# Ordering of the Pool engine's lower-half context split against its neighbouring instructions in the attention phase

A Trainium2 kernel in raw Bass, reviewed for correctness before it was run.

## The reference

~~~python
import numpy as np
import jax
import jax.numpy as jnp
def _softmax(x, axis=-1):
    return jax.nn.softmax(x, axis=axis)
def _gelu(x):
    return jax.nn.gelu(x, approximate=True)
def _silu(x):
    return jax.nn.silu(x)
def _sigmoid(x):
    return jax.nn.sigmoid(x)
def _layernorm(x, axis=-1, eps=1e-05):
    m = jnp.mean(x, axis=axis, keepdims=True)
    v = jnp.var(x, axis=axis, keepdims=True)
    return (x - m) / jnp.sqrt(v + eps)
def _scatter_add(tgt, idx, src, axis=0):
    return tgt.at[idx].add(src)
def _segment_sum(src, seg, n):
    return jax.ops.segment_sum(src, seg, n)
kernel_name = 'mk_perceiver_d1_seqx_r4_bc1ea7'
def setup_inputs(seed: int=0):
    np.random.seed(seed)
    _w = jnp.asarray
    def _rec_inputs():
        import jax
        import jax.numpy as jnp
        _rk = jax.random.key(seed)
        x = 7.22e-05 + 1 * jax.random.normal(jax.random.fold_in(_rk, 1), (32, 64, 256), jnp.float32)
        _lenS = 64 - jax.random.randint(jax.random.fold_in(_rk, 7), (32,), 0, max(1, 64 // 4) + 1, jnp.int32)
        _lenS2 = 1601 - jax.random.randint(jax.random.fold_in(_rk, 8), (32,), 0, max(1, 1601 // 4) + 1, jnp.int32)
        _ctx_768P = jax.random.normal(jax.random.fold_in(_rk, 11), (32, 16, 192), jnp.float32)
        _ctx_768c = jax.random.dirichlet(jax.random.fold_in(_rk, 511), 0.3 * jnp.ones((16,), jnp.float32), (32, 1601))
        _ctx_768t = jnp.einsum('bsk,bkd->bsd', _ctx_768c, _ctx_768P)
        _ctx_768t = _ctx_768t * jax.lax.rsqrt(jnp.mean(jnp.square(_ctx_768t)) + 1e-12) * 0.953939
        ctx_768 = -7.36909e-05 + 0.999899 * (_ctx_768t + 0.3 * jax.random.normal(jax.random.fold_in(_rk, 611), (32, 1601, 192), jnp.float32))
        return (x, ctx_768)
    x, ctx_768 = _rec_inputs()
    def _L0_xattn_setup():
        import jax, jax.numpy as jnp
        import numpy as np
        NUM_HEADS = 16
        HEAD_DIM = 64
        INNER = NUM_HEADS * HEAD_DIM
        QUERY_DIM = 256
        CONTEXT_DIM = 192
        SCALE = HEAD_DIM ** (-0.5)
        key = jax.random.key(seed)
        ks = jax.random.split(key, 6)
        B, NQ, NKV = (8, 256, 512)
        query = jax.random.normal(ks[0], (B, NQ, QUERY_DIM), dtype=jnp.float32)
        context = jax.random.normal(ks[1], (B, NKV, CONTEXT_DIM), dtype=jnp.float32)
        w_q = jax.random.normal(ks[2], (QUERY_DIM, INNER), dtype=jnp.float32) * QUERY_DIM ** (-0.5)
        w_kv = jax.random.normal(ks[3], (CONTEXT_DIM, 2 * INNER), dtype=jnp.float32) * CONTEXT_DIM ** (-0.5)
        w_out = jax.random.normal(ks[4], (INNER, QUERY_DIM), dtype=jnp.float32) * INNER ** (-0.5)
        b_out = jax.random.normal(ks[5], (QUERY_DIM,), dtype=jnp.float32) * 0.01
        return {'query': query, 'context': context, 'w_q': w_q, 'w_kv': w_kv, 'w_out': w_out, 'b_out': b_out}
    _L0_xattn_all = _L0_xattn_setup()
    _L0_xattn_in = {k: v for k, v in _L0_xattn_all.items() if k in ('w_q', 'w_kv', 'w_out', 'b_out')}
    del _L0_xattn_all
    def _L0_attn_setup():
        import jax, jax.numpy as jnp
        import numpy as np
        H = 256
        B = 8
        T = 512
        key = jax.random.key(seed)
        ks = jax.random.split(key, 12)
        s = 1.0 / np.sqrt(H)
        return {'x': jax.random.normal(ks[0], (B, T, H), dtype=jnp.float32), 'time_decay': jax.random.normal(ks[1], (H,), dtype=jnp.float32) * 0.1, 'time_first': jax.random.normal(ks[2], (H,), dtype=jnp.float32) * 0.1, 'time_mix_key': jax.random.uniform(ks[3], (1, 1, H), dtype=jnp.float32), 'time_mix_value': jax.random.uniform(ks[4], (1, 1, H), dtype=jnp.float32), 'time_mix_receptance': jax.random.uniform(ks[5], (1, 1, H), dtype=jnp.float32), 'Wk': jax.random.normal(ks[6], (H, H), dtype=jnp.float32) * s, 'Wv': jax.random.normal(ks[7], (H, H), dtype=jnp.float32) * s, 'Wr': jax.random.normal(ks[8], (H, H), dtype=jnp.float32) * s, 'Wo': jax.random.normal(ks[9], (H, H), dtype=jnp.float32) * s, 'bo': jax.random.normal(ks[10], (H,), dtype=jnp.float32) * 0.01}
    _L0_attn_all = _L0_attn_setup()
    _L0_attn_in = {k: v for k, v in _L0_attn_all.items() if k in ('time_decay', 'time_first', 'time_mix_key', 'time_mix_value', 'time_mix_receptance', 'Wk', 'Wv', 'Wr', 'Wo', 'bo')}
    del _L0_attn_all
    def _L0_ffn_setup():
        import jax, jax.numpy as jnp
        import numpy as np
        B, S, D = (4, 512, 256)
        N_EXPERTS, EXPERT_SIZE = (16, 64)
        WIDTH = N_EXPERTS * EXPERT_SIZE
        key = jax.random.key(seed)
        k_x, k_w1, k_w2, k_g = jax.random.split(key, 4)
        x = jax.random.normal(k_x, (B, S, D), dtype=jnp.float32)
        w1 = jax.random.normal(k_w1, (D, WIDTH), dtype=jnp.float32) / np.sqrt(D).astype(np.float32)
        b1 = jnp.zeros((WIDTH,), dtype=jnp.float32)
        w2 = jax.random.normal(k_w2, (WIDTH, D), dtype=jnp.float32) / np.sqrt(WIDTH).astype(np.float32)
        b2 = jnp.zeros((D,), dtype=jnp.float32)
        return {'x': x, 'w1': w1, 'b1': b1, 'w2': w2, 'b2': b2}
    _L0_ffn_all = _L0_ffn_setup()
    _L0_ffn_in = {k: v for k, v in _L0_ffn_all.items() if k in ('w1', 'b1', 'w2', 'b2')}
    del _L0_ffn_all
    return {'x': x, 'ctx_768': ctx_768, 'L0_xattn_w_q': _L0_xattn_in['w_q'], 'L0_xattn_w_kv': _L0_xattn_in['w_kv'], 'L0_xattn_w_out': _L0_xattn_in['w_out'], 'L0_xattn_b_out': _L0_xattn_in['b_out'], 'L0_attn_time_decay': _L0_attn_in['time_decay'], 'L0_attn_time_first': _L0_attn_in['time_first'], 'L0_attn_time_mix_key': _L0_attn_in['time_mix_key'], 'L0_attn_time_mix_value': _L0_attn_in['time_mix_value'], 'L0_attn_time_mix_receptance': _L0_attn_in['time_mix_receptance'], 'L0_attn_Wk': _L0_attn_in['Wk'], 'L0_attn_Wv': _L0_attn_in['Wv'], 'L0_attn_Wr': _L0_attn_in['Wr'], 'L0_attn_Wo': _L0_attn_in['Wo'], 'L0_attn_bo': _L0_attn_in['bo'], 'L0_ffn_w1': _L0_ffn_in['w1'], 'L0_ffn_b1': _L0_ffn_in['b1'], 'L0_ffn_w2': _L0_ffn_in['w2'], 'L0_ffn_b2': _L0_ffn_in['b2']}
def reference(x, ctx_768, L0_xattn_w_q, L0_xattn_w_kv, L0_xattn_w_out, L0_xattn_b_out, L0_attn_time_decay, L0_attn_time_first, L0_attn_time_mix_key, L0_attn_time_mix_value, L0_attn_time_mix_receptance, L0_attn_Wk, L0_attn_Wv, L0_attn_Wr, L0_attn_Wo, L0_attn_bo, L0_ffn_w1, L0_ffn_b1, L0_ffn_w2, L0_ffn_b2):
    import jax
    import jax.numpy as jnp
    def _L0_xattn_ref(query, context, w_q, w_kv, w_out, b_out):
        import jax, jax.numpy as jnp
        import numpy as np
        NUM_HEADS = 16
        HEAD_DIM = 64
        INNER = NUM_HEADS * HEAD_DIM
        QUERY_DIM = 256
        CONTEXT_DIM = 192
        SCALE = HEAD_DIM ** (-0.5)
        B, NQ, _ = query.shape
        NKV = context.shape[1]
        q = query @ w_q
        kv = context @ w_kv
        k, v = jnp.split(kv, 2, axis=-1)
        q = q.reshape(B, NQ, NUM_HEADS, HEAD_DIM).transpose(0, 2, 1, 3)
        k = k.reshape(B, NKV, NUM_HEADS, HEAD_DIM).transpose(0, 2, 1, 3)
        v = v.reshape(B, NKV, NUM_HEADS, HEAD_DIM).transpose(0, 2, 1, 3)
        scores = jnp.einsum('bhqd,bhkd->bhqk', q, k) * SCALE
        attn = jax.nn.softmax(scores, axis=-1)
        out = jnp.einsum('bhqk,bhkd->bhqd', attn, v)
        out = out.transpose(0, 2, 1, 3).reshape(B, NQ, INNER)
        return out @ w_out + b_out
    def _L0_attn_ref(x, time_decay, time_first, time_mix_key, time_mix_value, time_mix_receptance, Wk, Wv, Wr, Wo, bo):
        import jax, jax.numpy as jnp
        import numpy as np
        H = 256
        B = 8
        T = 512
        shifted = jnp.pad(x, ((0, 0), (1, 0), (0, 0)))[:, :-1]
        k_in = x * time_mix_key + shifted * (1.0 - time_mix_key)
        v_in = x * time_mix_value + shifted * (1.0 - time_mix_value)
        r_in = x * time_mix_receptance + shifted * (1.0 - time_mix_receptance)
        k = jnp.einsum('bth,oh->bto', k_in, Wk)
        v = jnp.einsum('bth,oh->bto', v_in, Wv)
        r = jax.nn.sigmoid(jnp.einsum('bth,oh->bto', r_in, Wr))
        td = jnp.exp(-jnp.exp(time_decay))
        def step(carry, kv):
            num, den = carry
            k_t, v_t = kv
            e = jnp.exp(time_first + k_t)
            out_t = (num + e * v_t) / (den + e)
            ek = jnp.exp(k_t)
            return ((td * num + ek * v_t, td * den + ek), out_t)
        init = (jnp.zeros((x.shape[0], x.shape[2]), x.dtype), jnp.zeros((x.shape[0], x.shape[2]), x.dtype))
        _, wkv = jax.lax.scan(step, init, (k.transpose(1, 0, 2), v.transpose(1, 0, 2)))
        wkv = wkv.transpose(1, 0, 2)
        return jnp.einsum('bth,oh->bto', r * wkv, Wo) + bo
    def _L0_ffn_ref(x, w1, b1, w2, b2):
        import jax, jax.numpy as jnp
        import numpy as np
        B, S, D = (4, 512, 256)
        N_EXPERTS, EXPERT_SIZE = (16, 64)
        WIDTH = N_EXPERTS * EXPERT_SIZE
        h = jax.nn.relu(jnp.einsum('bsd,dw->bsw', x, w1) + b1)
        return jnp.einsum('bsw,wd->bsd', h, w2) + b2
    x = x + _L0_xattn_ref(_layernorm(x, axis=-1), ctx_768, L0_xattn_w_q, L0_xattn_w_kv, L0_xattn_w_out, L0_xattn_b_out)
    x = x + _L0_attn_ref(_layernorm(x, axis=-1), L0_attn_time_decay, L0_attn_time_first, L0_attn_time_mix_key, L0_attn_time_mix_value, L0_attn_time_mix_receptance, L0_attn_Wk, L0_attn_Wv, L0_attn_Wr, L0_attn_Wo, L0_attn_bo)
    x = x + _L0_ffn_ref(_layernorm(x, axis=-1), L0_ffn_w1, L0_ffn_b1, L0_ffn_w2, L0_ffn_b2)
    return x
_drawn_inputs = setup_inputs
def setup_inputs(seed=0):
    import zlib
    import numpy as np
    out = dict(_drawn_inputs(seed))
    spreads = {'L0_ffn_b1': (0.0, 0.1), 'L0_ffn_b2': (0.0, 0.1)}
    factors = {'L0_xattn_b_out': 5.668,
     'L0_attn_time_decay': 5.774,
     'L0_attn_time_first': 7.222,
     'L0_attn_bo': 6.587}
    for name, (base, spread) in spreads.items():
        noise = np.random.default_rng([zlib.crc32(name.encode()), seed]).standard_normal(out[name].shape)
        drawn = base * np.exp(spread * noise) if base else spread * noise
        out[name] = jnp.asarray(drawn.astype(out[name].dtype))
    for name, factor in factors.items():
        out[name] = (out[name] * factor).astype(out[name].dtype)
    return out
~~~

## The kernel before

This version failed with a data race:

~~~text
RaceCondition: Serialization hazard (Pool instruction with Q7 core 4 reading SBUF partitions 64-79 then Pool instruction with Q7 core 0 reading SBUF partitions 64-79): the earlier instruction is Pool instruction #25 and engine Pool is only synchronized with Pool instructions through #22 when the current instruction issues; two Q7 cores both reading, or both writing, the same 16 SBUF partitions at the same time can corrupt data and hang the Pool engine (seen on trn2 hardware). Make the Pool engine wait for the earlier instruction's completion before it issues the current one.
Earlier instruction:
I-2133 :  PL TensorTensor wait:S[p2_pt_hi_done]>=6 out=[dt.float32r@p2_pt_lo_set+896:[[1664, 128], [1, 768]]] in=[dt.float32@p2_landed_set+3552:[[6656, 128], [32, 6], [416, 4], [1, 32]], dt.float32@p2_pt_hi_set+896:[[1664, 128], [1, 768]]] op=AluOpType.subtract  update:S[p2_pt_lo_done]++1
Current instruction:
I-2135 :  PL TensorTensor wait:S[p2_ct_b_hi_done]>=3 out=[dt.float32r@p2_ct_hi1_set+206658:[[3204, 64], [1, 802]]] in=[dt.float32@p2_stage_set+131072:[[2048, 64], [1, 802]], dt.float32@p2_ct_hi1_set+206658:[[3204, 64], [1, 802]]] op=AluOpType.subtract  update:S[p2_ct_b_done]++1
~~~

Parts that the change does not touch are left out, as marked.

~~~python
import numpy as np
import concourse.bass as bass
from concourse import mybir
from contextlib import ExitStack
F32 = mybir.dt.float32
F32R = mybir.dt.float32r
ALU = mybir.AluOpType
ACT = mybir.ActivationFunctionType
AX = mybir.AxisListType
P = 128
NB, NQ, DM = 32, 64, 256
NKV, DC = 1601, 192
NH, DH = 16, 64
INNER = NH * DH
HQ = NH * NQ
TOK = NB * NQ
TT = TOK // P
DCB = DC - P
SCALE = DH ** -0.5
EPS = 1e-5
def bits(ap):
    return ap.bitcast(F32)
def identity(nc, pool, ident, ident_done):
    nc.gpsimd.memset(ident[:, :], 0.0).then_inc(ident_done, 1)
    pool.wait_ge(ident_done, 1)
    nc.gpsimd.affine_select(out=ident[:, :], in_=ident[:, :], compare_op=ALU.not_equal, fill=1.0,
                            base=0, pattern=[[-1, P]], channel_multiplier=1).then_inc(ident_done, 1)
def project_queries(nc, x, w_q, wkT, qk_dram):
    KB = DM // P
    NC, CT = 4, TOK // 4
    CB = CT // NQ
    HP = NH // 2
    NSTG = 4
    PPB = HP // NSTG
    with ExitStack() as ctx:
        sb = lambda name, shape, dt=F32: ctx.enter_context(nc.sbuf_tensor("p1_" + name, shape, dt))
        pb = lambda name, shape: ctx.enter_context(nc.psum_tensor("p1_" + name, shape, F32))
        sem = lambda name: ctx.enter_context(nc.semaphore("p1_" + name))
# ... lines 39 to 63 left out
        NT = NC * KB
        AHEAD = KB
# ... lines 66 to 81 left out
        @block.gpsimd
        def _(pool):
            identity(nc, pool, ident, ident_done)
            pool.wait_ge(wq_hi_done, 1)
            nc.gpsimd.tensor_tensor(wq_lo[:, :, :], wq[:, :, :], bits(wq_hi[:, :, :]), ALU.subtract).then_inc(wq_lo_done, 1)
            pool.wait_ge(wk_hi_done, 1)
            nc.gpsimd.tensor_tensor(wks_lo[:, :, :], wks[:, :, :], bits(wks_hi[:, :, :]), ALU.subtract).then_inc(wk_lo_done, 1)
        def evacuate(eng, scalar, c, j, first):
# ... lines 90 to 213 left out
                    last.then_inc(qk_ready, 1)
            def chunk(c, first, last):
                for j in range(HP):
                    if first and j + AHEAD < NT:
                        transposes(j + AHEAD)
                    if j + 1 < HP:
                        q_pair(c, j + 1, first)
                    elif not last:
                        q_pair(c + 1, 0, False)
                    qk_pair(c, j, first)
            for n in range(AHEAD):
                transposes(n)
            q_pair(0, 0, True)
            chunk(0, True, False)
            with pe.Fori(1, NC - 1) as c:
                chunk(c, False, False)
            chunk(NC - 1, False, True)
def newton_rstd(nc, dve, std, std_done):
    nc.vector.reciprocal(std[:, 2, :], std[:, 1, :]).then_inc(std_done, 1)
    dve.wait_ge(std_done, 2)
    nc.vector.tensor_tensor(std[:, 2, :], std[:, 2, :], std[:, 0, :], ALU.mult).then_inc(std_done, 1)
    dve.wait_ge(std_done, 3)
    nc.vector.tensor_tensor(std[:, 1, :], std[:, 1, :], std[:, 2, :], ALU.add).then_inc(std_done, 1)
    dve.wait_ge(std_done, 4)
    nc.vector.reciprocal(std[:, 2, :], std[:, 1, :]).then_inc(std_done, 1)
    dve.wait_ge(std_done, 5)
    nc.vector.tensor_scalar(std[:, 3, :], std[:, 2, :], 2.0, None, ALU.mult).then_inc(std_done, 1)
    dve.wait_ge(std_done, 6)
def attend(nc, ctx_in, ctxT_in, qk_dram, o_dram):
    G, R = 4, 32
    KT = -(-NKV // P)
    GK = KT * R
    PW = G * GK
    LG = (NKV - (G - 1) * GK) // R
    SB = HQ // P
    STEPS = SB * NB
    SPB = 2
    SPP = SPB * SB
    PPB = SB // 2
    LAG = 4
    OB = DC // R
    CW = NKV + NKV % 2
    CHALF = [(0, 802), (802, CW)]
    EDGE = (CW - 2 * 512) // 4 * 2
    CHUNKS = [(0, EDGE), (EDGE, EDGE + 512), (EDGE + 512, EDGE + 1024), (EDGE + 1024, CW)]
    S0 = 512 - EDGE
    MID = EDGE + 512
    THALF = [(0, 7), (7, KT)]
    MOVES = 16 * G * G
    with ExitStack() as ctx:
        sb = lambda name, shape, dt=F32: ctx.enter_context(nc.sbuf_tensor("p2_" + name, shape, dt))
        pb = lambda name, shape: ctx.enter_context(nc.psum_tensor("p2_" + name, shape, F32))
        sem = lambda name: ctx.enter_context(nc.semaphore("p2_" + name))
        raw = sb("raw", [P, KT, DC])
        stage = sb("stage", [P, 2 * HQ])
        nat = [sb(f"nat{i}", [P, KT, 2 * DC], F32R) for i in range(2)]
        ct_hi = [sb(f"ct_hi{i}", [P, 2, CW], F32R) for i in range(2)]
        ct_lo = [sb(f"ct_lo{i}", [P, CW], F32R) for i in range(2)]
        q_hi = [sb(f"q_hi{i}", [P, 2, HQ], F32R) for i in range(2)]
        q_lo = [sb(f"q_lo{i}", [P, 2, HQ], F32R) for i in range(2)]
        prob = sb("prob", [P, PW])
        turned = sb("turned", [P, 4, PW])
        landed = sb("landed", [P, 4, G, KT, R])
        pt_hi, pt_lo = sb("pt_hi", [P, KT, G, R], F32R), sb("pt_lo", [P, KT, G, R], F32R)
        part, o_q = sb("part", [P, DC]), sb("o_q", [P, DC])
        o_t = sb("o_t", [P, OB, SB, R])
        halfmax, negmax = sb("halfmax", [P, 2, 2]), sb("negmax", [P, 2])
        rowsum, rowtot, rinv = sb("rowsum", [P, 2, 2]), sb("rowtot", [P, 2]), sb("rinv", [P, SB])
        scores = pb("scores", [P, 2048])
        acc = [pb(f"acc{i}", [P, 512]) for i in range(2)]
        raw_in, ct_a_in, ct_b_in, qk_in = sem("raw_in"), sem("ct_a_in"), sem("ct_b_in"), sem("qk_in")
        padded = sem("padded")
        ct_a_hi_done, ct_a_done = sem("ct_a_hi_done"), sem("ct_a_done")
        ct_b_hi_done, ct_b_done = sem("ct_b_hi_done"), sem("ct_b_done")
        q_hi_done, q_done = sem("q_hi_done"), sem("q_done")
        nat_hi_done, nat_done = sem("nat_hi_done"), sem("nat_done")
        left_ready, scores_ready = sem("left_ready"), sem("scores_ready")
        halfmax_done, max_done = sem("halfmax_done"), sem("max_done")
        exp_left, exp_done = sem("exp_left"), sem("exp_done")
        rowtot_done, rinv_done = sem("rowtot_done"), sem("rinv_done")
        turned_done = sem("turned_done")
        moved = [sem("moved0"), sem("moved1")]
        pt_hi_done, pt_lo_done = sem("pt_hi_done"), sem("pt_lo_done")
        acc_ready, part_done, acc_read, o_done = sem("acc_ready"), sem("part_done"), sem("acc_read"), sem("o_done")
        stored = [sem("stored0"), sem("stored1")]
        block = ctx.enter_context(nc.Block())
        first_a = turned[:, 0, 0:CW]
        first_q = turned[:, 1:3, :].rearrange("p s n -> p (s n)")[:, 0:2 * HQ].rearrange("p (k n) -> p k n", n=HQ)
        first_b = turned[:, 3, 0:CW]
        stage_q = stage[:, :].rearrange("p (k n) -> p k n", n=HQ)
        by_step = lambda t: t.rearrange("p (i s x) -> p s i x", s=SB, x=R)
        stepped = lambda t: t.rearrange("p (s i x) -> p s i x", i=G, x=R)
        by_tile = lambda slot, t0, t1: landed[:, slot, :, t0:t1, :].rearrange("p i t x -> p t i x")
        def passes(eng, body):
            body(0, True, False)
            with eng.Fori(1, NB // SPB - 1) as r:
                body(r, False, False)
            body(NB // SPB - 1, False, True)
        @block.sync
        def _(sp):
            def load_raw(n):
                src = ctx_in[bass.ds(n, 1), :, :].rearrange("a k c -> (a k) c")
                for g in range(G):
                    tiles = KT if g < G - 1 else LG
                    rows = src[g * GK:g * GK + tiles * R, :].rearrange("(t x) c -> x t c", x=R)
                    sp.dma_start(raw[g * R:(g + 1) * R, 0:tiles, :], rows).then_inc(raw_in, 16)
                tail = (G - 1) * GK + LG * R
                sp.dma_start(raw[(G - 1) * R:(G - 1) * R + NKV - tail, LG, :], src[tail:NKV, :]).then_inc(raw_in, 16)
            def load_ct_a(n, dst=stage):
                src = ctxT_in[bass.ds(n, 1), :, :].rearrange("a c k -> (a c) k")
                sp.dma_start(dst[:, 0:NKV], src[0:P, :]).then_inc(ct_a_in, 16)
            def load_ct_b(n, dst=stage):
                src = ctxT_in[bass.ds(n, 1), :, :].rearrange("a c k -> (a c) k")
                sp.dma_start(dst[0:DCB, 0:NKV], src[P:DC, :]).then_inc(ct_b_in, 16)
                sp.dma_start(dst[DCB:P, 0:NKV], src[P:DC, :]).then_inc(ct_b_in, 16)
            def load_qk(n, dst=stage_q):
                src = qk_dram[bass.ds(n, 1), :, :].rearrange("a c n -> (a c) n")
                sp.dma_start(dst[:, 0, :], src[0:P, :]).then_inc(qk_in, 16)
                sp.dma_start(dst[0:DCB, 1, :], src[P:DC, :]).then_inc(qk_in, 16)
                sp.dma_start(dst[DCB:P, 1, :], src[P:DC, :]).then_inc(qk_in, 16)
            def move(m, par, fresh):
                sp.wait_ge(turned_done, m * 2 + 2)
                if not fresh:
                    sp.wait_ge(pt_lo_done, m * 4 - 4)
                slots = slice(2 * par, 2 * par + 2)
                for i in range(G):
                    for g in range(G):
                        dst = landed[g * R:(g + 1) * R, slots, i, :, :].rearrange("p s t x -> p s (t x)")
                        sp.dma_start(dst, turned[i * R:(i + 1) * R, slots, g * GK:(g + 1) * GK]).then_inc(moved[par], 16)
            def store(b, half):
                sp.wait_ge(o_done, b * SB + (half + 1) * (SB // 2))
                w = SB // 2
                dst = o_dram[bass.ds(b, 1), :, :].rearrange("a (k x) (i n) -> i x (a k) n", x=R, i=G)
                for i in range(G):
                    src = o_t[i * R:(i + 1) * R, :, half * w:(half + 1) * w, :].rearrange("p k s x -> p k (s x)")
                    sp.dma_start(dst[i, :, :, half * w * R:(half + 1) * w * R], src).then_inc(stored[half], 16)
            def body(r, first, last):
                for u in range(SPB):
                    n = r * SPB + u
                    begins, ends = first and u == 0, last and u == SPB - 1
                    if not begins and not ends:
                        sp.wait_ge(ct_b_done, n * 2 + 2)
                        load_ct_a(n + 1)
                    if not begins:
                        move(n * PPB - 1, 1, False)
                        store(n - 1, 0)
                    if not ends:
                        sp.wait_ge(ct_a_done, n * 2 + 4)
                        load_qk(n + 1)
                    move(n * PPB, 0, begins)
                    if not ends:
                        sp.wait_ge(nat_done, n * 2 + 2)
                        load_raw(n + 1)
                    move(n * PPB + 1, 1, begins)
                    if not begins:
                        store(n - 1, 1)
                    if not ends:
                        sp.wait_ge(q_done, n * 2 + 4)
                        load_ct_b(n + 1)
                    move(n * PPB + 2, 0, False)
            sp.wait_ge(padded, 5)
            load_ct_a(0, first_a)
            load_qk(0, first_q)
            load_ct_b(0, first_b)
            load_raw(0)
            sp.wait_ge(ct_a_hi_done, 2)
            load_ct_a(1)
            passes(sp, body)
            move(NB * PPB - 1, 1, False)
            store(NB - 1, 0)
            store(NB - 1, 1)
            for s in stored:
                sp.wait_ge(s, 16 * G * NB)
        @block.gpsimd
        def _(pool):
            nc.gpsimd.memset(first_a[:, NKV:CW], 0.0).then_inc(padded, 1)
            nc.gpsimd.memset(first_b[:, NKV:CW], 0.0).then_inc(padded, 1)
            nc.gpsimd.memset(stage[:, NKV:CW], 0.0).then_inc(padded, 1)
            nc.gpsimd.memset(prob[:, NKV:PW], 0.0).then_inc(padded, 1)
            pool.wait_ge(padded, 4)
            nc.gpsimd.memset(raw[(G - 1) * R:P, :, :], 0.0).then_inc(padded, 1)
            pool.wait_ge(padded, 5)
            def low(p, slot):
                for h, (t0, t1) in enumerate(THALF):
                    pool.wait_ge(pt_hi_done, p * 2 + (h + 1))
                    nc.gpsimd.tensor_tensor(pt_lo[:, t0:t1, :, :], by_tile(slot, t0, t1), bits(pt_hi[:, t0:t1, :, :]),
                                            ALU.subtract).then_inc(pt_lo_done, 1)
            def prepare(n, u, par, ends):
                if u in (0, 1) and not ends:
                    lo, hi = CHALF[u]
                    pool.wait_ge(ct_a_hi_done, n * 2 + (3 + u))
                    nc.gpsimd.tensor_tensor(ct_lo[1 - par][:, lo:hi], stage[:, lo:hi], bits(ct_hi[1 - par][:, 0, lo:hi]),
                                            ALU.subtract).then_inc(ct_a_done, 1)
                if u in (3, 4) and not ends:
                    pool.wait_ge(q_hi_done, n * 2 + u)
                    nc.gpsimd.tensor_tensor(stepped(q_lo[1 - par][:, u - 3, :]), by_step(stage_q[:, u - 3, :]),
                                            bits(stepped(q_hi[1 - par][:, u - 3, :])), ALU.subtract).then_inc(q_done, 1)
                if u in (6, 7) and not ends:
                    lo, hi = CHALF[u - 6]
                    pool.wait_ge(ct_b_hi_done, n * 2 + (u - 3))
                    dst = ct_hi[1 - par][DCB:P, 1, lo:hi]
                    nc.gpsimd.tensor_tensor(dst, stage[DCB:P, lo:hi], bits(dst), ALU.subtract).then_inc(ct_b_done, 1)
            def prepare_nat(n, h, par):
                t0, t1 = THALF[h]
                x = nat[par]
                pool.wait_ge(nat_hi_done, n * 2 + (h + 1))
                nc.gpsimd.tensor_tensor(x[:, t0:t1, DC:2 * DC], raw[:, t0:t1, :], bits(x[:, t0:t1, 0:DC]),
                                        ALU.subtract).then_inc(nat_done, 1)
            def body(r, first, last):
                for j in range(SPP):
                    u, n, par = j % SB, r * SPB + j // SB, j // SB
                    begins, ends = first and j < SB, last and j >= SB
                    if not (first and j < LAG):
                        low(r * SPP + (j - LAG), j % 4)
                    prepare(n, u, par, ends)
                    if u == 2 and not begins:
                        prepare_nat(n, 1, par)
                    if u == 5 and not ends:
                        prepare_nat(n + 1, 0, 1 - par)
            passes(pool, body)
            for j in range(LAG):
                low(STEPS + j - LAG, j % 4)
        @block.scalar
        def _(act):
            def half_out(p, ring, par, fresh):
                act.wait_ge(acc_ready, p + 1)
                act.wait_ge(rinv_done, p + 1)
                if not fresh:
                    act.wait_ge(acc_read, p)
                nc.scalar.activation(part[:, :], acc[par][:, DC:2 * DC], ACT.Copy, scale=rinv[:, ring:ring + 1]).then_inc(part_done, 1)
            def high(p, count, slot, fresh):
                act.wait_ge(moved[slot // 2], count)
                if not fresh:
                    act.wait_ge(acc_ready, p)
                for t0, t1 in THALF:
                    nc.scalar.activation(pt_hi[:, t0:t1, :, :], by_tile(slot, t0, t1), ACT.Copy).then_inc(pt_hi_done, 1)
            def prepare(n, u, par, ends):
                if u in (0, 1) and not ends:
                    lo, hi = CHALF[u]
                    act.wait_ge(ct_a_in, n * 16 + 32)
                    nc.scalar.activation(ct_hi[1 - par][:, 0, lo:hi], stage[:, lo:hi], ACT.Copy).then_inc(ct_a_hi_done, 1)
                if u in (3, 4) and not ends:
                    act.wait_ge(qk_in, n * 48 + 96)
                    nc.scalar.activation(stepped(q_hi[1 - par][:, u - 3, :]), by_step(stage_q[:, u - 3, :]), ACT.Copy).then_inc(q_hi_done, 1)
                if u in (6, 7) and not ends:
                    lo, hi = CHALF[u - 6]
                    act.wait_ge(ct_b_in, n * 32 + 64)
                    nc.scalar.activation(ct_hi[1 - par][:, 1, lo:hi], stage[:, lo:hi], ACT.Copy).then_inc(ct_b_hi_done, 1)
            def prepare_nat(n, h, par, fresh):
                t0, t1 = THALF[h]
                act.wait_ge(raw_in, n * 80 + 80)
                if not fresh:
                    act.wait_ge(acc_ready, n * SB - SB)
                nc.scalar.activation(nat[par][:, t0:t1, 0:DC], raw[:, t0:t1, :], ACT.Copy).then_inc(nat_hi_done, 1)
            def step(r, j, first):
                s, par = r * SPP + j, j % 2
                act.wait_ge(max_done, s + 1)
                if not (first and j == 0):
                    act.wait_ge(turned_done, s)
                for h, (lo, hi, done) in enumerate(((0, MID, exp_left), (MID, NKV, exp_done))):
                    nc.scalar.activation(prob[:, lo:hi], scores[:, S0 + lo:S0 + hi], ACT.Exp, bias=negmax[:, par:par + 1],
                                         accum_out=rowsum[:, par, h:h + 1]).then_inc(done, 1)
            def drain(r, j, first):
                if not (first and j < LAG + 1):
                    half_out(r * SPP + (j - LAG - 1), (j - LAG - 1) % SB, (j - LAG - 1) % 2, first and j == LAG + 1)
            def raise_high(r, j, first):
                if not (first and j < LAG):
                    p = r * SPP + (j - LAG)
                    high(p, (r * (SPP // 4) + j // 4) * MOVES, j % 4, first and j == LAG)
            def body(r, first, last):
                for j in range(SPP):
                    u, n, par = j % SB, r * SPB + j // SB, j // SB
                    begins, ends = first and j < SB, last and j >= SB
                    drain(r, j, first)
                    raise_high(r, j, first)
                    step(r, j, first)
                    prepare(n, u, par, ends)
                    if u == 2 and not begins:
                        prepare_nat(n, 1, par, first and j < 2 * SB)
                    if u == 5 and not ends:
                        prepare_nat(n + 1, 0, 1 - par, begins)
            act.wait_ge(ct_a_in, 16)
            nc.scalar.activation(ct_hi[0][:, 0, :], first_a, ACT.Copy).then_inc(ct_a_hi_done, 2)
            act.wait_ge(qk_in, 48)
            for k in range(2):
                nc.scalar.activation(stepped(q_hi[0][:, k, :]), by_step(first_q[:, k, :]), ACT.Copy).then_inc(q_hi_done, 1)
            act.wait_ge(ct_b_in, 32)
            nc.scalar.activation(ct_hi[0][:, 1, :], first_b, ACT.Copy).then_inc(ct_b_hi_done, 2)
            act.wait_ge(raw_in, 80)
            nc.scalar.activation(nat[0][:, :, 0:DC], raw[:, :, :], ACT.Copy).then_inc(nat_hi_done, 2)
            act.wait_ge(padded, 5)
            passes(act, body)
            for j in range(LAG + 1):
                drain(NB // SPB, j, False)
                if j < LAG:
                    raise_high(NB // SPB, j, False)
        @block.vector
        def _(dve):
            def out(p, ring, par, fresh_half):
                dve.wait_ge(part_done, p + 1)
                nc.vector.scalar_tensor_tensor(o_q[:, :], acc[par][:, 0:DC], rinv[:, ring:ring + 1], part[:, :], ALU.mult,
                                               ALU.add).then_inc(acc_read, 1)
                dve.wait_ge(acc_read, p + 1)
                if fresh_half is not None:
                    dve.wait_ge(stored[ring // (SB // 2)], fresh_half)
                nc.vector.transpose(o_t[:, :, ring, :], o_q[:, :].rearrange("p (k x) -> p k x", x=R)).then_inc(o_done, 1)
            def drain(r, j, first):
                if first and j < LAG + 1:
                    return
                k = j - LAG - 1
                ring, batch = k % SB, k // SB
                fresh = ring % (SB // 2) != 0 or (first and batch == 0)
                out(r * SPP + k, ring, k % 2, None if fresh else (r * SPB + batch) * (16 * G))
            def step(r, j, first):
                s, par = r * SPP + j, j % 2
                dve.wait_ge(left_ready, s + 1)
                nc.vector.tensor_reduce(halfmax[:, par, 0:1], scores[:, S0:S0 + MID], AX.X, ALU.max, negate=True).then_inc(halfmax_done, 1)
                dve.wait_ge(scores_ready, s + 1)
                nc.vector.tensor_reduce(halfmax[:, par, 1:2], scores[:, S0 + MID:S0 + NKV], AX.X, ALU.max,
                                        negate=True).then_inc(halfmax_done, 1)
                dve.wait_ge(halfmax_done, s * 2 + 2)
                nc.vector.tensor_tensor(negmax[:, par:par + 1], halfmax[:, par, 0:1], halfmax[:, par, 1:2], ALU.min).then_inc(max_done, 1)
                drain(r, j, first)
                dve.wait_ge(exp_done, s + 1)
                if not (first and j < 4):
                    dve.wait_ge(moved[j // 2 % 2], (r * (SPP // 4) + j // 4) * MOVES)
                nc.vector.transpose(turned[:, j % 4, :], prob[:, :]).then_inc(turned_done, 1)
                nc.vector.tensor_tensor(rowtot[:, par:par + 1], rowsum[:, par, 0:1], rowsum[:, par, 1:2], ALU.add).then_inc(rowtot_done, 1)
                dve.wait_ge(rowtot_done, s + 1)
                nc.vector.reciprocal(rinv[:, j % SB:j % SB + 1], rowtot[:, par:par + 1]).then_inc(rinv_done, 1)
            def body(r, first, last):
                for j in range(SPP):
                    step(r, j, first)
            lower = slice(DCB, P)
            dve.wait_ge(ct_a_hi_done, 2)
            nc.vector.tensor_tensor(ct_lo[0][:, :], first_a, bits(ct_hi[0][:, 0, :]), ALU.subtract).then_inc(ct_a_done, 2)
            for k in range(2):
                dve.wait_ge(q_hi_done, k + 1)
                nc.vector.tensor_tensor(stepped(q_lo[0][:, k, :]), by_step(first_q[:, k, :]), bits(stepped(q_hi[0][:, k, :])),
                                        ALU.subtract).then_inc(q_done, 1)
            dve.wait_ge(ct_b_hi_done, 2)
            nc.vector.tensor_tensor(ct_hi[0][lower, 1, :], first_b[lower], bits(ct_hi[0][lower, 1, :]), ALU.subtract).then_inc(ct_b_done, 2)
            dve.wait_ge(nat_hi_done, 2)
            nc.vector.tensor_tensor(nat[0][:, :, DC:2 * DC], raw[:, :, :], bits(nat[0][:, :, 0:DC]), ALU.subtract).then_inc(nat_done, 2)
            passes(dve, body)
            for j in range(LAG + 1):
                drain(NB // SPB, j, False)
        @block.tensor
        def _(pe):
            def step_scores(r, j, first):
                s, b, par = r * SPP + j, r * SPB + j // SB, j // SB
                if j % SB == 0:
                    pe.wait_ge(ct_a_done, b * 2 + 2)
                    pe.wait_ge(q_done, b * 2 + 2)
                    pe.wait_ge(ct_b_done, b * 2 + 2)
                q = lambda t, k: t[par][:, k, (j % SB) * P:(j % SB + 1) * P]
                for c, (lo, hi) in enumerate(CHUNKS):
                    if c % 2 == 0 and not (first and j == 0):
                        pe.wait_ge(exp_left if c == 0 else exp_done, s)
                    ct_a, ct_b, ct_al = (t[:, lo:hi] for t in (ct_hi[par][:, 0, :], ct_hi[par][:, 1, :], ct_lo[par]))
                    terms = ((q(q_hi, 0), ct_a), (q(q_lo, 0), ct_a), (q(q_hi, 0), ct_al), (q(q_hi, 1), ct_b), (q(q_lo, 1), ct_b))
                    for m, (w, x) in enumerate(terms):
                        last = nc.tensor.matmul(scores[:, S0 + lo:S0 + hi], w, x, start=m == 0, stop=m == len(terms) - 1)
                    if c == 1:
                        last.then_inc(left_ready, 1)
                last.then_inc(scores_ready, 1)
            def product(r, j, first):
                k = j - LAG
                p, b, x = r * SPP + k, r * SPB + k // SB, nat[k // SB % 2]
                if not (first and k < 2):
                    pe.wait_ge(acc_read, p - 1)
                for h, (t0, t1) in enumerate(THALF):
                    if k % SB == 0:
                        pe.wait_ge(nat_done, b * 2 + (h + 1))
                    pe.wait_ge(pt_lo_done, p * 2 + (h + 1))
                    for t in range(t0, t1):
                        nc.tensor.matmul(acc[k % 2][:, 0:2 * DC], pt_hi[:, t, :, :].rearrange("p i x -> p (i x)"), x[:, t, :], start=t == 0, stop=False,
                                         skip_group_check=True)
                        last = nc.tensor.matmul(acc[k % 2][:, 0:DC], pt_lo[:, t, :, :].rearrange("p i x -> p (i x)"), x[:, t, 0:DC], start=False,
                                                stop=t == KT - 1, skip_group_check=True)
                last.then_inc(acc_ready, 1)
            def body(r, first, last):
                for j in range(SPP):
                    step_scores(r, j, first)
                    if not (first and j < LAG):
                        product(r, j, first)
            passes(pe, body)
            for j in range(LAG):
                product(NB // SPB, j, False)
def attention_output(nc, w_kv, w_out, b_out, x, o_dram, resid):
    NC, CT = 4, TOK // 4
    CB, CTT = CT // NQ, CT // P
    HP = NH // 2
    DEEP = 4
    W = 2 * NQ
    with ExitStack() as ctx:
        sb = lambda name, shape, dt=F32: ctx.enter_context(nc.sbuf_tensor("p3_" + name, shape, dt))
        pb = lambda name, shape: ctx.enter_context(nc.psum_tensor("p3_" + name, shape, F32))
        sem = lambda name: ctx.enter_context(nc.semaphore("p3_" + name))
        wv = sb("wv", [P, 2, INNER])
        wo = sb("wo", [P, HP, DM])
        wv_hi, wv_lo = sb("wv_hi", [P, 2, HP, 2, P], F32R), sb("wv_lo", [P, 2, HP, 2, P], F32R)
        wo_hi, wo_lo = sb("wo_hi", [P, HP, DM], F32R), sb("wo_lo", [P, HP, DM], F32R)
# ... lines 617 to 664 left out
        @block.gpsimd
        def _(pool):
            nc.gpsimd.memset(bits(wv_hi[:, :, :, :, :]), 0.0).then_inc(zeroed, 1)
            def split(c, j):
                i = j % DEEP
                pool.wait_ge(oa_hi_done, c * HP + (j + 1))
                nc.gpsimd.tensor_tensor(oa_lo[i][:, :, :], oa[i][:, :, :], bits(oa_hi[i][:, :, :]),
                                        ALU.subtract).then_inc(oa_lo_done, 1)
            def chunk(c, first, last):
                for j in range(HP):
                    split_next(c, j, last, split)
                    if first:
                        if j == 0:
                            pool.wait_ge(x_in, 16)
                            pool.wait_ge(b_in, 16)
                        for t in range(j * TT // HP, (j + 1) * TT // HP):
                            nc.gpsimd.tensor_tensor(resid[:, t, :], resid[:, t, :], bias[:, :], ALU.add).then_inc(biased, 1)
            for j in range(DEEP):
                split(0, j)
            over_chunks(pool, chunk)
        def wv_place(dst, blk, r):
            half = slice(r * DH, (r + 1) * DH)
# ... lines 687 to 786 left out
def mix_and_feed(nc, channels, squares, bo, w1, b1_cols, w2, b2, resid, out):
    NC, CT = 4, TOK // 4
    CB, CTT = CT // NQ, CT // P
    KB = DM // P
    WIDTH = w1.shape[1]
    FB = WIDTH // P
    NM = 3 * KB
    BR = 33
    with ExitStack() as ctx:
        sb = lambda name, shape, dt=F32: ctx.enter_context(nc.sbuf_tensor("p4_" + name, shape, dt))
        pb = lambda name, shape: ctx.enter_context(nc.psum_tensor("p4_" + name, shape, F32))
        sem = lambda name: ctx.enter_context(nc.semaphore("p4_" + name))
# ... lines 799 to 849 left out
        LN = CTT + 7 + 1 + 5
        WS = 9
# ... lines 852 to 880 left out
        @block.gpsimd
        def _(pool):
            identity(nc, pool, ident, ident_done)
            nc.gpsimd.memset(bias_raw[:, :, :], 0.0).then_inc(bias_zero, 1)
            nc.gpsimd.memset(xnT[:, :, :, 0:1], 0.0).then_inc(zeroed, 1)
# ... lines 886 to 888 left out
            nc.gpsimd.memset(tdm[:, :, :, :], 1.0).then_inc(zeroed, 1)
            pool.wait_ge(zeroed, 2 * KB + 2)
            nc.gpsimd.memset(tdm[:, :, :, 0:1], 0.0).then_inc(zeroed, 1)
            nc.gpsimd.memset(bits(ones[:, :]), 1.0).then_inc(ones_done, 1)
            def mixed_sub(c):
                for n in range(NM):
                    k, m = n // 3, n % 3
                    pool.wait_ge(mix_hi, c * NM + (n + 1))
                    nc.gpsimd.tensor_tensor(mixed_lo[:, m, k, :], mixed[:, m, :, :].rearrange("p b q -> p (b q)"),
                                            bits(mixed_hi[:, m, k, :]), ALU.subtract).then_inc(mix_lo, 1)
            def wkv_sub(c):
                for o in range(KB):
                    pool.wait_ge(wkv_hi_done, c * KB + (o + 1))
                    nc.gpsimd.tensor_tensor(wkv_lo[:, o, :], wkv[o][:, :], bits(wkv_hi[:, o, :]), ALU.subtract).then_inc(wkv_lo_done, 1)
            def feed_sub(c):
                for k in range(KB):
                    pool.wait_ge(tp_read[1], c * KB + (k + 1))
                    nc.gpsimd.tensor_tensor(zT_lo[:, k, :], zT[:, k, :], bits(zT_hi[:, k, :]), ALU.subtract).then_inc(zT_lo_done, 1)
            def hidden_sub(c):
                for f in range(FB):
                    pool.wait_ge(hid_done, c * FB + (f + 1))
                    if not fresh(c) and f == 0:
                        pool.wait_ge(y_ready, c * CTT)
                    nc.gpsimd.tensor_tensor(hid_lo[:, f, :], hid[f % 2][:, :], bits(hid_hi[:, f, :]), ALU.subtract).then_inc(hid_lo_done, 1)
            def run(i, stages):
# ... lines 914 to 921 left out
                if isinstance(i, int) and i == -2:
                    pool.wait_ge(w2_hi_done, 1)
                    nc.gpsimd.tensor_tensor(w2_lo[:, :, :], w2_raw, bits(w2_hi[:, :, :]), ALU.subtract).then_inc(w2_lo_done, 1)
            passes(pool, run)
        @block.scalar
        def _(act):
# ... lines 928 to 1230 left out
def kernel(x, ctx_768, L0_xattn_w_q, L0_xattn_w_kv, L0_xattn_w_out, L0_xattn_b_out, L0_attn_time_decay,
# ... lines 1232 to 1246 left out
    t = {name: nc.dram_tensor(f"in_{name}", a.shape, F32, kind="ExternalInput").ap() for name, a in data.items()}
    out = nc.dram_tensor("out_x", (NB, NQ, DM), F32, kind="ExternalOutput").ap()
    qk_dram = nc.dram_tensor("qk_scratch", (NB, DC, HQ), F32).ap()
    o_dram = nc.dram_tensor("o_scratch", (NB, DC, HQ), F32).ap()
# ... lines 1251 to 1253 left out
def perceiver_layer(nc, t, qk_dram, o_dram, out):
    project_queries(nc, t["x"], t["w_q"], t["wkT"], qk_dram)
    attend(nc, t["ctx"], t["ctxT"], qk_dram, o_dram)
    with nc.sbuf_tensor("resid", [P, TT, DM], F32) as resid:
# ... lines 1258 to 1260 left out
~~~

## The change

The Pool engine computes the low part of the second context block on partitions 64–127, next to other Pool work that spans all 128 partitions. An instruction that starts at partition 64 divides its partitions among the Q7 cores differently from one that starts at partition 0 (in the report Q7 core 0 reads partitions 64–79, which Q7 core 4 reads in the 128-partition instruction), so here it must not overlap these neighbours. The change makes Pool wait for its latest `pt_lo` subtraction before the half-height instruction, and for that instruction's own completion before it goes on.

~~~diff
--- before.py
+++ after.py
@@ -410,10 +410,12 @@
                                             bits(stepped(q_hi[1 - par][:, u - 3, :])), ALU.subtract).then_inc(q_done, 1)
                 if u in (6, 7) and not ends:
                     lo, hi = CHALF[u - 6]
                     pool.wait_ge(ct_b_hi_done, n * 2 + (u - 3))
+                    pool.wait_ge(pt_lo_done, (n * SB + u - LAG) * 2 + 2)
                     dst = ct_hi[1 - par][DCB:P, 1, lo:hi]
                     nc.gpsimd.tensor_tensor(dst, stage[DCB:P, lo:hi], bits(dst), ALU.subtract).then_inc(ct_b_done, 1)
+                    pool.wait_ge(ct_b_done, n * 2 + (u - 3))
             def prepare_nat(n, h, par):
                 t0, t1 = THALF[h]
                 x = nat[par]
                 pool.wait_ge(nat_hi_done, n * 2 + (h + 1))
~~~

## The check

The check is the build for the chip, then a run in the instruction-level simulator with its race detector on. The run must end, and the outputs must be finite and agree with the reference within bounds. The ways it can end:

A. it passes
B. a data race: two accesses to the same memory (SBUF, PSUM or DRAM) that nothing orders, a PSUM bank conflict among them
C. a semaphore race: a wait that different increments can meet, or an increment or clear that is not ordered with a wait and can change what the wait sees
D. deadlock or hang: instructions wait on each other for ever, whether the build finds the cycle, the simulator stops, or the run times out
E. NaN or inf turns up in an output or on the way
F. wrong values: finite, but they differ from the reference by more than the check allows
G. a read of memory that was never written or still holds another tile's data, or an access out of bounds
H. the build refuses the kernel: no space, an operand or instruction that the hardware rules do not allow, or a check of the builder such as low-precision accumulation
I. the chip stops the program with an error

## The review, before the run

**Pool before the half-height subtract (riskiest).** The reported pair is `low(2)`, h=1 (#25, 128 partitions) and the `ct_b` subtract on partitions 64–127. The Trainium skill's GPSIMD Engine Reference states that consecutive Pool instructions are no barrier between Q7 cores and that a wait on the producer's semaphore is needed. In `body` the Pool order at u=5 is `low`, the q-free `prepare`, then `prepare_nat(n + 1, 0, ...)`. At u=6 it is `low` h=0, `low` h=1, then `ct_b`.

The new wait is `pt_lo_done >= (n * SB + u - LAG) * 2 + 2`. With SB=8 and LAG=4, n=0 and u=6 give 6. `low` adds 2 per p, and after p=0,1,2 the count is 6, whose last increment belongs to #25. In general n·8+u equals r·SPP+j, so the value is 2(p+1) for the p just issued. At n=1, u=6, p is 10 and the wait is 22. Nothing but Pool increments `pt_lo_done`.

The `prepare_nat` instruction from u=5 increments `nat_done`, not `pt_lo_done`, but it precedes both `low` halves in the queue. Every core takes instructions in order, and the report's "synchronized ... through #22" counts a prefix. Waiting for #25 therefore covers it.

**Pool after the half-height subtract.** The next Pool instruction is `low` h=0 of the following step, on all 128 partitions. `pool.wait_ge(ct_b_done, n * 2 + (u - 3))` stands between them. The count starts with 2 from the vector engine's `then_inc(ct_b_done, 2)`. Pool adds one at u=6 and one at u=7, giving 2n+3 and 2n+4, exactly the waited values. After u=7 the wait sits at the end of a batch or of the loop body, before the next `low`.

**Two incrementers of `ct_b_done`.** The DVE +2 comes before its loop. Pool's first +1 follows `ct_b_hi_done >= 3`, which the scalar engine raises at u=6 after `max_done` from DVE. The increments are ordered, and 3 needs both. `ct_a_done` has the same structure.

**Deadlock.** Both new waits concern instructions Pool has already issued, which need nothing later from Pool. Step u=6 or 7 is never below LAG, so `low` always ran first. In the last batch `ends` skips both the subtract and its waits.

**`stage` reuse.** `load_ct_a(n+1)` waits for `ct_b_done` 2n+2, `load_qk` for `ct_a_done` 2n+4, and `load_ct_b` for `q_done` 2n+4. Each count is reached only after Pool's read, which itself follows the scalar read. The pad column 1601 later holds old q data, but max and exp stop at NKV=1601 columns.

**`ct_hi[1 - par]`.** Scalar writes it after `step`, where `max_done` s+1 implies that PE finished the previous batch's scores. Pool rewrites the lower half in place after `ct_b_hi_done`. PE waits for `ct_b_done` 2b+2.

**Transfers.** Each `move` adds 256 = MOVES. `landed` reuse at 4m−4 covers both steps of pair m−2. Raw, qk and ct_b counts of 80, 48 and 32 match the DMA numbers. `stored` reaches 64 per half per batch.

**PSUM.** Scores occupy columns 224–1825; the halves split at column 1024, a bank boundary. `exp_left` and `exp_done` guard rewriting. The two `acc` banks are guarded by `acc_ready`, `part_done` and `acc_read`.

**Numerics and layout.** Partitions 64–127 of q block 1 duplicate 0–63, so hi and lo of the second context block sum correctly. The 32×32 transposes, `by_step` and the store agree on query i·256+s·32+x.

**Other Pool partition starts.** `raw[(G - 1) * R:P]` is fenced by `padded` 4 and 5. The visible Pool operands of the third and fourth phases take all partitions of their tensors. The build sees only more `wait_ge` expressions of a form already used.

**Least trusted:** the Pool lines left out of the fourth phase, and everything past the old stopping point, which that run never reached.

A 0.82, B 0.07, C 0.02, D 0.03, E 0.01, F 0.03, G 0.01, H 0.01, I 0.00.

Forecast: A

## The result

The version failed with a data race.

~~~text
RaceCondition: Single-core race (core 0)
WRITE(p2_o_q) without proper synchronization with prior op READ(p2_o_q) which is DVE instruction #2235, but this WRITE is only synchronized with DVE instructions through #2234.
Prior Instruction I-4298 : DVE StreamTranspose wait:S[p2_acc_read]>=252 out=[dt.float32@p2_o_t_set+96:[[1536, 128], [256, 6], [1, 32]]] in=[dt.float32@p2_o_q_set:[[192, 128], [1, 192]]]  update:S[p2_o_done]++1
Current Instruction I-4300 : DVE TensorScalarPtr wait:S[p2_part_done]>=253 out=[dt.float32@p2_o_q_set:[[192, 128], [1, 192]]] in=[dt.float32@p2_acc0_set:[[512, 128], [1, 192]], dt.float32@p2_rinv_set+4:[[8, 128], [1, 1]], dt.float32@p2_part_set:[[192, 128], [1, 192]]] op0=AluOpType.mult reverse0=False op1=AluOpType.add reverse1=False apply_transpose=False is_tensor_scalar_addr=False is_scalar_tensor_tensor=True is_tensor_tensor_scan=False negate_second_output=False  update:S[p2_acc_read]++1
~~~

## The repair

A later version passed the same check. Against the failing version:

~~~diff
--- before.py
+++ after.py
@@ -505,33 +505,35 @@
             nc.scalar.activation(nat[0][:, :, 0:DC], raw[:, :, :], ACT.Copy).then_inc(nat_hi_done, 2)
             act.wait_ge(padded, 5)
             passes(act, body)
             for j in range(LAG + 1):
                 drain(NB // SPB, j, False)
                 if j < LAG:
                     raise_high(NB // SPB, j, False)
         @block.vector
         def _(dve):
-            def out(p, ring, par, fresh_half):
+            def out(p, ring, par, fresh_half, first):
                 dve.wait_ge(part_done, p + 1)
+                if not first:
+                    dve.wait_ge(o_done, p)
                 nc.vector.scalar_tensor_tensor(o_q[:, :], acc[par][:, 0:DC], rinv[:, ring:ring + 1], part[:, :], ALU.mult,
                                                ALU.add).then_inc(acc_read, 1)
                 dve.wait_ge(acc_read, p + 1)
                 if fresh_half is not None:
                     dve.wait_ge(stored[ring // (SB // 2)], fresh_half)
                 nc.vector.transpose(o_t[:, :, ring, :], o_q[:, :].rearrange("p (k x) -> p k x", x=R)).then_inc(o_done, 1)
             def drain(r, j, first):
                 if first and j < LAG + 1:
                     return
                 k = j - LAG - 1
                 ring, batch = k % SB, k // SB
                 fresh = ring % (SB // 2) != 0 or (first and batch == 0)
-                out(r * SPP + k, ring, k % 2, None if fresh else (r * SPB + batch) * (16 * G))
+                out(r * SPP + k, ring, k % 2, None if fresh else (r * SPB + batch) * (16 * G), first and k == 0)
             def step(r, j, first):
                 s, par = r * SPP + j, j % 2
                 dve.wait_ge(left_ready, s + 1)
                 nc.vector.tensor_reduce(halfmax[:, par, 0:1], scores[:, S0:S0 + MID], AX.X, ALU.max, negate=True).then_inc(halfmax_done, 1)
                 dve.wait_ge(scores_ready, s + 1)
                 nc.vector.tensor_reduce(halfmax[:, par, 1:2], scores[:, S0 + MID:S0 + NKV], AX.X, ALU.max,
                                         negate=True).then_inc(halfmax_done, 1)
                 dve.wait_ge(halfmax_done, s * 2 + 2)
                 nc.vector.tensor_tensor(negmax[:, par:par + 1], halfmax[:, par, 0:1], halfmax[:, par, 1:2], ALU.min).then_inc(max_done, 1)
~~~

## Why

The fault is a write-after-read race on the single buffer `o_q`, in Vector-engine code that the change does not touch. `out(p)` writes `o_q` with `scalar_tensor_tensor`, waits `dve.wait_ge(acc_read, p + 1)`, and then reads `o_q` with `nc.vector.transpose(o_t[:, :, ring, :], o_q[...])`. The `acc_read` wait orders the write before the read within one trip. Nothing in `out` orders that read before the write of the next trip. Only other waits in the surrounding code could supply that order.

The message identifies the trips. The prior transpose waits for `acc_read` >= 252, so p = 251. Its output offset 96 is ring 3 times 32, and 251 mod 8 is 3. The current instruction waits for `part_done` >= 253, so p = 252. It reads `acc0`, and `rinv` at +4, which is ring 4.

These trips lie in the closing loop `drain(NB // SPB, j, False)`. With r = 16, j = 0 gives p = 256 − 5 = 251 and j = 1 gives p = 252.

Inside `passes`, each `drain` is followed by the `turned` transpose, the `rowtot` add and `dve.wait_ge(rowtot_done, s + 1)`. The next step then waits on `halfmax_done` before its own `drain`. Both waits are on Vector instructions queued after the earlier `o_q` read. The checker counts synchronization as a prefix ("through #2234"), so they cover that read. The trip p = 251 is covered too, because the rest of the last `step`, with its `rowtot_done` wait, stands between it and p = 250.

In the closing loop the drains stand back to back. Before the write of p = 252, Vector's latest own wait is `acc_read` >= 252, which is met by the write of p = 251.

The remaining wait, `part_done` >= 253, comes from the scalar engine's `half_out(252)`. Its waits are `acc_ready`, `rinv_done` and `acc_read` >= 252. None of them rests on the transpose, whose only increment is `o_done`. Synchronization therefore reaches #2234, and the transpose is #2235, exactly as reported. The pairs 252/253, 253/254 and 254/255 have the same gap; 251/252 is merely the first.

The fault was already in the earlier version, whose run stopped at the Pool instruction that overlapped #25 and never got this far. The Pool change did its own job. Tensor waits for `ct_b_done` >= 64 before the scores of batch 31, so every half-height Pool subtract had finished before p = 252, and none was reported.

The line of the repair that removes the fault is `dve.wait_ge(o_done, p)`, placed before the write. Only the transpose in `out` increments `o_done`, by 1 each, so p increments mean that the transposes through p − 1 have completed. This is real ordering, not a silenced check. It cannot deadlock, because the awaited transpose is already ahead in Vector's own queue.

The new `first` parameter and `first and k == 0` only exempt p = 0, where the wait would be for zero. In the steady loop the wait is redundant for this hazard, and the closing loop is where it is needed. The repaired version passed the whole check, so the check found no later fault behind this one.

## On a chip

The evidence does not settle whether a chip would give wrong values here. The Trainium skill's VectorE page (DVE Perf Modes) measures stale data for a same-engine read after a write with no semaphore, but it reports no measurement of a later instruction's write following an earlier instruction's read, which is the case here. What is shown is that the race detector objects.

## The review in hindsight

The review never mentions `o_q`. Its PSUM paragraph says "The two `acc` banks are guarded by `acc_ready`, `part_done` and `acc_read`", which is true of the banks. It stops there and does not follow the same `out` function to its SBUF scratch. That left unchecked whether the existing waits protect a buffer that Vector alone reads and writes.

Listing the waits between the transpose of one `out` and the `scalar_tensor_tensor` of the next would have shown the gap. In the loop `rowtot_done` and `halfmax_done` stand between them. In `for j in range(LAG + 1): drain(NB // SPB, j, False)` only `part_done` does, and the latest Vector instruction that `half_out` waits for is the one that raises `acc_read`, which precedes the transpose.

The Pool analysis was right, and the run bore it out. Naming "everything past the old stopping point" as least trusted was also right, but the printed Vector tail there was not traced. The forecast was A, with 0.07 on B.

## What to carry to other kernels

When a repair moves a run past its first race, trace the code after the old stopping point for the same class of fault on every engine. For each single scratch buffer that one engine both writes and reads, find the wait that orders the last read before the next write; a wait that proves the write done does not prove the read done. Check the prologue and the drain loop separately from the steady loop, since waits that happen to lie between two trips can vanish when the same helper is called back to back.
